# A change to a kernel

A Trainium2 kernel in raw Bass. Each change is traced through the code before it is run; then its result is given, and at the end why.

## The inputs

The reference program's inputs, by name, type and shape:

~~~text
x: float32 [16, 128, 256]
ctx_2048: float32 [16, 128, 256]
mask_BxSx4224_bf0: bool [16, 128, 528]
L0_xattn_wq: float32 [256, 256]
L0_xattn_wk: float32 [256, 256]
L0_xattn_wv: float32 [256, 256]
L0_xattn_wo: float32 [256, 256]
L0_ffn_wa: float32 [256, 16]
L0_ffn_rg: float32 [16, 256, 128]
L0_ffn_rgb: float32 [16, 128]
L0_ffn_rw1: float32 [16, 256, 128]
L0_ffn_rb1: float32 [16, 128]
L0_ffn_rw2: float32 [16, 128, 256]
L0_ffn_rb2: float32 [16, 256]
L0_ffn_sg: float32 [2, 256, 128]
L0_ffn_sgb: float32 [2, 128]
L0_ffn_sw1: float32 [2, 256, 128]
L0_ffn_sb1: float32 [2, 128]
L0_ffn_sw2: float32 [2, 128, 256]
L0_ffn_sb2: float32 [2, 256]
L1_xattn_Wq: float32 [128, 128]
L1_xattn_bq: float32 [128]
L1_xattn_Wk: float32 [32, 128]
L1_xattn_bk: float32 [32]
L1_xattn_Wv: float32 [32, 128]
L1_xattn_bv: float32 [32]
L1_xattn_Wo: float32 [128, 128]
L1_xattn_bo: float32 [128]
L1_ffn_W_up: float32 [1024, 256]
L1_ffn_W_gate: float32 [1024, 256]
L1_ffn_W_down: float32 [256, 1024]
~~~

## The kernel

This version passes the check below. Parts that the changes do not touch are left out, as marked.

~~~python
from contextlib import ExitStack
import numpy as np
import concourse.bass as bass
from concourse import mybir
ALU = mybir.AluOpType
ACT = mybir.ActivationFunctionType
AX = mybir.AxisListType
F32 = mybir.dt.float32
BF16 = mybir.dt.bfloat16
F16 = mybir.dt.float16
U32 = mybir.dt.uint32
I32 = mybir.dt.int32
P = 128
B = 16
D = 256
DB = D // P
GB = 4
NG = B // GB
TOK = GB * P
E = 16
ES = 18
# ... lines 22 to 25 left out
KV = 4
HD = P // H
T = D
# ... lines 29 to 38 left out
EW = 6 * D
BLOCKS = 2 * B + E
PAIRS = BLOCKS // 2
SLOTS = BLOCKS * P
REGION = (B + 1) * P
SHARED_FIRST = 10
UNITS = [("shared", n // 2, n % 2) for n in range(SHARED_FIRST)]
UNITS += [("routed", n, 0) for n in range(PAIRS)]
UNITS += [("shared", n // 2, n % 2) for n in range(SHARED_FIRST, B)]
LATE = SHARED_FIRST + PAIRS
AHEAD = 2
# ... lines 50 to 63 left out
def stage_of(what, i):
    if i >= LATE:
        return what + "5"
    return "downr" if what == "down" and UNITS[i][0] == "routed" else what
PAIRS_C = GB // 2
# ... lines 69 to 74 stand in the diff
def scores():
    at, t = [], 0
    for s in range(STEPS + 2):
        room = 0 if pauses(s) else STEPS if s > STEPS else min(2, max(0, s - 2 - t))
        at.append(list(range(t, min(t + room, STEPS))))
        t += len(at[-1])
    return at
# ... lines 82 to 91 stand in the diff
        later += [("q", g + 1)] if g + 1 < NG else []
        later += [("xt2", g - 1)] if g else []
        later += [("at", g)]
        later += [("k", g + 1)] if g + 1 < NG else []
        later += [("scales",)] if g == 0 else []
        later += [("route", g - 1), ("gates", g - 1)] if g else []
        later += [("o", g)]
        later += [("rows0", g + 2)] if g + 2 < NG else []
# ... lines 100 to 121 stand in the diff
    p = [("xt2", 3), ("route", 3), ("gates", 3), ("rank", 3), ("hidden", 0), ("split", 0), ("spot", 3),
         ("hidden", 1), ("split", 1), ("raw", 0), ("scatter", 8), ("high", 8)]
    p += [("scatter", t) for t in range(9, B)] + [("ct", 0)]
    for i in range(len(UNITS)):
        p += [("down", i)]
        if i + 2 < len(UNITS):
            p += [("hidden", i + 2)]
        p += [("evict", i)]
# ... lines 130 to 140 stand in the diff
    if g + 1 < NG:
        t = GB * (g + 1)
        if o == 1:
            for n in range(GB):
                side[n] += [("combine", t + n)]
# ... lines 146 to 153 stand in the diff
        if o == 4:
            side[0] += [("q1r", t + 1)]
            side[1] += [("q1", t + 2)]
            side[2] += [("q1r", t + 2)]
# ... lines 158 to 192 left out
def attention():
    p, flushed, last = [], set(), -1
    for s, steps in enumerate(scores()):
        going, side = s < STEPS, around(s)
# ... lines 197 to 233 left out
def tiles_of(piece):
# ... lines 235 to 241 left out
    if what in ("route", "rank", "turned", "total"):
        return [(what, n, "main", 1, 1)]
    if what == "starts":
        return [(what, n, "main", 1, 2)]
# ... lines 246 to 252 stand in the diff
    if what == "down":
        return [(stage_of("down", n), n, "st" if n >= LATE else "main", 1, 1)]
    if what == "ct":
# ... lines 256 to 281 left out
        self.bank, self.full, self.empty, self.parts, self.after, self.counter = {}, {}, {}, {}, {}, {}
        owner, at, filled, emptied = {}, dict.fromkeys(RINGS, 0), {}, {}
# ... lines 284 to 296 left out
        self.stages = list(emptied)
# ... lines 298 to 310 left out
def build(nc, a):
    with ExitStack() as ctx:
        def sb(name, shape, dt=F32):
            return ctx.enter_context(nc.sbuf_tensor(name, shape, dt))
        def sem(name):
            return ctx.enter_context(nc.semaphore(name))
        def sems(name, n):
            return [sem(f"{name}{k}") for k in range(n)]
        def part(region, at, size, dt=F32):
            v = region[:, at:at + size]
            return v if dt == F32 else v.bitcast(dt)
# ... lines 322 to 324 left out
        raw = part(wqkvo, 0, 2048)
# ... lines 326 to 329 left out
        wk1, wk1r, wv1 = sb("wk1", [P, KV * HD]), sb("wk1r", [P, KV * HD]), sb("wv1", [P, KV * HD])
        bq1, bk1, bv1 = sb("bq1", [P, 2]), sb("bk1", [P, 2]), sb("bv1", [P, KV * HD])
        wo1, bo1 = sb("wo1", [P, P]), sb("bo1", [P, 1])
        rope = sb("rope", [P, 4, T])
# ... lines 334 to 345 left out
        wsum, wscale, half, ffn_c = sb("wsum", [P, 3, 2]), sb("wscale", [P, 3]), sb("half", [P, 3, 2]), sb("ffn_c", [P, 4])
# ... lines 347 to 363 left out
        posf, pos = sb("posf", [P, 2 * B]), sb("pos", [P, 2 * B], U32)
        need, blocks_of, blocks_row = sb("need", [E, E]), sb("blocks_of", [E, 1]), sb("blocks_row", [E, E])
        total = sb("total", [E, 1])
# ... lines 367 to 377 left out
        rows = part(xrow, 0, 4096, F16).rearrange("p (b k) -> p b k", b=B)
        tmp = sb("tmp", [P, 1536])
        scaled = part(tmp, 0, 1536).rearrange("p (n e k) -> p n e k", n=2, e=3)
        RW = sb("RW", [P, ES * EW // 2])
# ... lines 382 to 384 left out
        RS = sb("RS", [P, 16384])
# ... lines 386 to 389 left out
        v_sb = [part(RS, 4096 + 1024 * k, 1024).rearrange("p (b k) -> p b k", b=GB) for k in range(2)]
        atT = [part(RS, 6144 + 1024 * k, 1024).rearrange("p (a b c) -> p a b c", a=GB, b=DB) for k in range(2)]
        xn1 = [part(RS, 6144 + 1024 * k, 1024).rearrange("p (b k) -> p b k", b=GB) for k in range(2)]
# ... lines 393 to 400 stand in the diff
        yhi, ylo = (part(RS, 4096 + 256 * k, 256, F16).rearrange("p (n k) -> p n k", n=2) for k in range(2))
        yo = part(RS, 4608, 512 * YO_SLOTS).rearrange("p (n b k) -> p n b k", n=YO_SLOTS, b=2)
        tpos = part(RS, 6144, 1024, F16)
# ... lines 404 to 418 left out
        QS = [part(r, at, 4096, BF16).rearrange("p (b h k) -> p b h k", b=PAIRS_C, h=H) for r, at in ((xrow, 0), (RW, 4096))]
        KS = [part(r, at, 1024, BF16).rearrange("p (b h k) -> p b h k", b=PAIRS_C, h=KV) for r, at in ((tmp, 0), (RS, 15360))]
        WS = [part(RS, 8192 + 768 * k, 768, F16) for k in range(2 * WS_SLOTS)]
# ... lines 422 to 427 stand in the diff
        ys = nc.dram_tensor("expert_scratch", [SLOTS, D], F32, kind="Internal").ap()
        kd = nc.dram_tensor("k_scratch", [NG, TERMS, GB, HD, KV, T], BF16, kind="Internal").ap()
        qd = nc.dram_tensor("q_scratch", [B, TERMS, P, T], BF16, kind="Internal").ap()
        ud = nc.dram_tensor("inv_scratch", [B // 2, KV, KV, 2, T], F32, kind="Internal").ap()
        filled = {name: sem(f"filled_{name}") for name in sorted(set(RING.counter.values()))}
        emptied = {st: sem(f"emptied_{st}") for st in RING.stages}
        x_in, ctx_in, ctxT_in = sems("x_in", NG), sems("ctx_in", 2), sems("ctxT_in", 2)
        w_attn0, w_attn0v, w_small = sem("w_attn0"), sem("w_attn0v"), sem("w_small")
        w_queries = sem("w_queries")
        w_chunk = sems("w_chunk", CHUNKS)
        consts, zeroed, pads = sem("consts"), sem("zeroed"), sem("pads")
        mags_done, mags_full, scale_step = sem("mags_done"), sem("mags_full"), sem("scale_step")
        w_scaled, w_high, w_low = sem("w_scaled"), sem("w_high"), sem("w_low")
        ln_stats, ln_mv, ln_rstd, ln_done = (sems(n, 2) for n in ("ln_stats", "ln_mv", "ln_rstd", "ln_done"))
        neg_max, sums_inv = sem("neg_max"), sem("sums_inv")
        row_hi, row_lo, base_sum = sem("row_hi"), sem("row_lo"), sem("base_sum")
        k_step, k_split = sem("k_step"), sem("k_split")
# ... lines 445 to 451 stand in the diff
        y_stored = sems("y_stored", YO_SLOTS)
        raw_in, abs_sums = sem("raw_in"), sem("abs_sums")
        quant_step, tern_done, ffn_consts = sem("quant_step"), sem("tern_done"), sem("ffn_consts")
        y_back, combined = sems("y_back", PAIRS_C), sem("combined")
        q_step, q_split = sems("q_step", 2), sems("q_split", 2)
        q_stacked, k_stacked = sems("q_stacked", GB), sem("k_stacked")
        q_stored = sems("q_stored", 2)
        m_stacked = sems("m_stacked", 4)
        weighted = sem("weighted")
        nd_in, sums_in = sems("nd_in", PAIRS_C), sems("sums_in", PAIRS_C)
        den_inv, inv_stored, normed = sem("den_inv"), sem("inv_stored"), sem("normed")
        x_hi, h_hi, h_lo = sem("x_hi"), sem("h_hi"), sem("h_lo")
        stored = sem("stored")
        block = ctx.enter_context(nc.Block())
        def tile(stage, n, banks=1):
            at = RING.bank[stage, n]
            return ps[:, at, :] if banks == 1 else ps[:, at:at + banks, :].rearrange("p a b -> p (a b)")
        def full(stage, n):
            return filled[RING.counter[stage]], RING.full[stage, n]
        def empty(stage, n, done=None):
            return emptied[stage], RING.empty[stage, n] - (0 if done is None else RING.parts[stage, n] - done)
        def norm(n, g, count=1):
            return (n // 2 * NG + g) * count
        def split_queries(eng, n):
            g, j = divmod(n, GB)
            eng.tensor_tensor(q_rot[:, j, :], qr[:, 0, j % 2, :], qr[:, 1, j % 2, :], ALU.add).then_inc(q_step[j % 2], 1)
            eng.wait_ge(q_step[j % 2], 4 * (n // 2) + 1)
# ... lines 479 to 482 left out
            eng.tensor_tensor(qres[:, j, :], q_rot[:, j, :], qsplit[:, j, 0, :], ALU.subtract).then_inc(q_step[j % 2], 1)
# ... lines 484 to 486 left out
            eng.tensor_tensor(qsplit[:, j, 2, :], qres[:, j, :], qsplit[:, j, 1, :], ALU.subtract).then_inc(q_split[j % 2], 1)
# ... lines 488 to 492 left out
        def _(sp):
# ... lines 494 to 496 left out
            def load_ctxT(g):
                for eb in range(DB):
                    sp.dma_start(kcat[g % 2][:, eb, :, 0, :], a["ctxT"][GB * g:GB * g + GB, eb].rearrange("b p k -> p b k"))\
                        .then_inc(ctxT_in[g % 2], 16)
            def load_ctx(g):
                sp.dma_start(ctx_sb[g % 2], a["ctx"][GB * g:GB * g + GB].rearrange("b s d -> s b d")).then_inc(ctx_in[g % 2], 16)
# ... lines 503 to 526 left out
            sp.dma_start(bv1[:], a["bv1"].broadcast_to([P, KV * HD])).then_inc(w_small, 16)
# ... lines 528 to 534 left out
            sp.dma_start(iota_e[:], a["iota"].broadcast_to([P, E])).then_inc(w_small, 16)
# ... lines 536 to 538 left out
            def load_rows(l):
# ... lines 540 to 542 left out
                    last = LAST_USER[l - XT_SLOTS]
                    sp.wait_ge(*full(stage_of("up", last), last))
                if kind == "shared":
                    sp.wait_ge(xd_stored[n // 2], 16)
# ... lines 547 to 553 stand in the diff
                    _, from_rows[n] = nc.values_load_multi_w_load_instructions(
                        from_of[0:1, 2 * n:2 * n + 4], engines=[mybir.EngineType.SP], min_val=0, max_val=E * REGION - P,
                        skip_runtime_bounds_check_because="a block ends in its expert's region and begins there or in the zeros ahead of it; it is 0 where no expert holds it")
                for b in range(2):
                    first = from_rows[n - n % 2][2 * (n % 2) + b]
                    sp.dma_start_transpose(XT[slot][:, :, b * P:(b + 1) * P], xs[bass.ds(first, P), :]).then_inc(xt_in[slot], 16)
            def first_routed_rows():
                for l in range(SHARED_FIRST // 2, SHARED_FIRST // 2 + XT_SLOTS):
                    load_rows(l)
            def load_raw(n):
# ... lines 564 to 567 left out
                sp.dma_start(raw, a[("wup", "wgate", "wdown")[n]]).then_inc(raw_in, 16)
            def at(g):
# ... lines 570 to 572 left out
                if g == 0:
                    for c in range(3, 6):
                        load_chunk(c)
                    for dst, src in ((wq1, "wq1"), (wq1r, "wq1r"), (bq1, "bq1"), (bo1, "bo1")):
                        sp.dma_start(dst[:], a[src]).then_inc(w_queries, 16)
                    for q in range(KV):
                        sp.dma_start(wo1[32 * q:32 * q + 32, :], a["wo1"].rearrange("(r q h) e -> q r h e", r=HD, q=KV)[q])\
                            .then_inc(w_queries, 16)
# ... lines 581 to 599 stand in the diff
                for l, user in LAST_USER.items():
                    if user == i and i >= SHARED_FIRST and l + XT_SLOTS < len(LOADS):
                        load_rows(l + XT_SLOTS)
            def evict(i):
                kind, n, _ = UNITS[i]
                if kind == "routed":
                    sp.wait_ge(*empty("downr", i))
                    sp.dma_start(ys[2 * P * n:2 * P * (n + 1), :].rearrange("(b p) k -> p b k", p=P), yo[:, n % YO_SLOTS, :, :])\
                        .then_inc(y_stored[n % YO_SLOTS], 16)
            def keys(g):
# ... lines 610 to 618 stand in the diff
                for i in range(2):
                    if g < 2:
                        at = 64 * i + ROWS
                        sp.dma_start(KS[g][at:at + 2, :, :, :].rearrange("r b h (x k) -> r (b h x) k", k=P),
# ... lines 623 to 627 left out
            def q1(n):
# ... lines 629 to 631 left out
                if g >= 2:
                    sp.wait_ge(*full("st", 4 * (SPG * (g - 1) - 1) + 3))
# ... lines 634 to 657 left out
            def take(t):
# ... lines 659 to 670 left out
            def inverses(n):
# ... lines 672 to 676 left out
                    sp.wait_ge(normed, 2 * (n - 2) + 2)
                for q in range(KV):
                    sp.dma_start(den[32 * q:32 * q + 32, 2 * p:2 * p + 2, :].rearrange("r i k -> r (i k)"),
                                 ud[n, q].rearrange("(o h) i k -> o h (i k)", o=1).broadcast_to([HD, KV, 2 * T])).then_inc(nd_in[p], 16)
# ... lines 681 to 687 stand in the diff
                    does[what](*n)
            sp.wait_ge(stored, 16 * NG)
        @block.gpsimd
        def _(pool):
# ... lines 692 to 705 left out
            def normalise(n, g):
                k, group = n % 2, slice(GB * g, GB * g + GB)
                pool.wait_ge(ln_mv[k], norm(n, g + 1))
                pool.tensor_scalar(var[k][:, group], mv[k][:, group, 1], LN_EPS, None, ALU.add).then_inc(ln_rstd[k], 1)
# ... lines 710 to 726 left out
            def rows1(g):
                normalise(1, g)
                group = acc[:, GB * g:GB * g + GB, :].rearrange("p b k -> p (b k)")
                pool.wait_ge(ln_done[1], GB * (g + 1))
                pool.tensor_tensor(group, group, xn1[g % 2].rearrange("p b k -> p (b k)"), ALU.add).then_inc(base_sum, 1)
            def split_keys(g):
# ... lines 733 to 748 stand in the diff
            def high(n):
                c = CHUNK_ORDER[n]
                third, m = divmod(c, 3)
# ... lines 752 to 756 left out
            def scatter(t):
                pool.wait_ge(spotted, t // GB + 1)
                pool.wait_ge(row_lo, t // GB + 1)
                for n in (2 * t, 2 * t + 1):
                    pool.indirect_dma_start(xs, bass.IndirectOffsetOnAxis(spot[:, n:n + 1], 0), rows[:, t, :], None)\
                        .then_inc(scattered, 16)
            def gather(n):
                if n >= 2:
                    pool.wait_ge(combined, 2 * (2 * n - 2))
                else:
                    pool.wait_ge(placed, 1)
                    for k in range(YO_SLOTS):
                        pool.wait_ge(y_stored[k], 16 * ((PAIRS - 1 - k) // YO_SLOTS + 1))
# ... lines 770 to 773 left out
            def rows2(n):
                pair = slice(2 * n, 2 * n + 2)
                pool.wait_ge(ln_mv[0], NG + n + 1)
                pool.tensor_scalar(var[0][:, pair], mv[0][:, pair, 1], LN_EPS, None, ALU.add).then_inc(ln_rstd[0], 1)
                pool.wait_ge(ln_rstd[0], 2 * (NG + n + 1) - 1)
                pool.tensor_tensor(rstd[0][:, pair], var[0][:, pair], minus_half[:, 0:2], ALU.pow).then_inc(ln_rstd[0], 1)
                if n >= 2:
                    pool.wait_ge(ln_rstd[0], 2 * (NG + n + 1))
# ... lines 782 to 787 left out
            def q1(n):
                if n not in DVE_SPLITS:
                    pool.wait_ge(*empty("q1", n))
# ... lines 791 to 793 left out
            def ffn(n):
# ... lines 795 to 798 left out
                pool.tensor_tensor(hlo[:, e, :], h_sb[:, e % 2, :], hhi[:, e, :], ALU.subtract).then_inc(h_lo, 1)
            does = dict(rows0=rows0, rows1=rows1, split_keys=split_keys, scales=scales, high=high, scatter=scatter, gather=gather,
# ... lines 801 to 807 left out
        def _(act):
# ... lines 809 to 828 left out
                    act.activation(atT[g % 2][:, 2 * n:2 * n + 2, :, :].rearrange("p a b c -> p (a b c)"), tile("at", 2 * g + n),
                                   ACT.Copy).then_inc(emptied["at"], 1)
            def rows1(g):
                act.wait_ge(ln_done[1], GB * (g + 1))
                act.activation(rows[:, GB * g:GB * g + GB, 0:D], xn1[g % 2], ACT.Copy, scale=X_SCALE).then_inc(row_hi, 1)
# ... lines 834 to 843 left out
            def high(n):
# ... lines 845 to 854 left out
            def hidden(i):
# ... lines 856 to 862 left out
                for b in range(RING.parts[gate, i]):
                    at = slice(0, 2 * P) if kind == "shared" else slice(b * P, (b + 1) * P)
                    if kind == "routed" and n == 0:
                        act.wait_ge(*empty("blocks", 0))
# ... lines 867 to 869 left out
            def split(i):
                act.wait_ge(*empty(stage_of("up", i), i))
                if i >= 2:
                    act.wait_ge(*full(stage_of("down", i - 2), i - 2))
                act.activation(yhi[:, i % 2, :], y_sb[:, i % 2, :], ACT.Copy, scale=fac[:, 4:5]).then_inc(y_hi, 1)
            def evict(i):
# ... lines 876 to 882 left out
            def ct(g):
                act.wait_ge(*full("ct", g))
                if g >= 2:
                    last = UNITS.index(("shared", 2 * (g - 2) + 1, 1))
                    act.wait_ge(*full(stage_of("down", last), last))
                else:
                    act.wait_ge(*full("route", NG - 1))
                    act.wait_ge(scale_step, SCALE_STEPS)
                act.activation(combT[g % 2], tile("ct", g)[0:ES, :], ACT.Copy, scale=fac[0:ES, 5:6]).then_inc(emptied["ct"], 1)
            def magnitudes(n):
                act.wait_ge(raw_in, 16 * (n + 1))
                act.activation(tern[n][:], raw, ACT.Abs, accum_out=wsum[:, n, 0:1]).then_inc(abs_sums, 1)
            def st(n):
                act.wait_ge(*full("st", n))
# ... lines 897 to 899 left out
                act.activation(PT[:, k, :, :].rearrange("p i k -> p (i k)"), tile("st", n, 2), ACT.Exp, scale=float(HD) ** -0.5)\
                    .then_inc(emptied["st"], 1)
            def take(t):
# ... lines 903 to 912 left out
            def stack(n):
                g, r = divmod(n, 4)
                for i in range(2):
                    for k, rest in enumerate((mhi, mlo)):
                        act.wait_ge(*empty("mt", n, k + 1))
                        row = 64 * i + ROWS + k
                        act.dma_start(QS[g % 2][row:row + 1, r // 2, 8 * (r % 2):8 * (r % 2) + 8, :].rearrange("r h k -> r (h k)"),
                                      rest[16 * i:16 * i + 16, r, :]).then_inc(m_stacked[r], 16)
# ... lines 921 to 942 left out
            does = dict(xt=xt, q=q, s=s, at=at, rows1=rows1, xt2=xt2, route=route, high=high, hidden=hidden, split=split,
                        evict=evict, ct=ct, abs=magnitudes, st=st, take=take, stack=stack, xt4=xt4, ffn=ffn)
# ... lines 945 to 948 left out
        def _(pe):
            def done(i, stage):
                i.then_inc(filled[RING.counter[stage]], 1)
            def mm(out, lhsT, rhs, first=True, last=True):
                return pe.matmul(out, lhsT, rhs, start=first, stop=last)
            def room(stage, n):
                for before in RING.after[stage, n]:
                    pe.wait_ge(*empty(*before))
# ... lines 957 to 981 left out
            def s(g):
                pe.wait_ge(*empty("q", 2 * g + 1))
                pe.wait_ge(*empty("k", 2 * g + 1))
                pe.wait_ge(ctxT_in[g % 2], 16 * DB * (g // 2 + 1))
# ... lines 986 to 1002 left out
            def pt(g):
# ... lines 1004 to 1008 left out
                            i = pe.transpose(tile("pt", 2 * g + n)[:, (j % 2) * D + kb * P:(j % 2) * D + (kb + 1) * P],
                                             pr[g % 2][:, j, kb * P:(kb + 1) * P], ident[:])
                    done(i, "pt")
            def at(g):
                pe.wait_ge(ctx_in[g % 2], 16 * (g // 2 + 1))
                pe.wait_ge(*empty("v", 2 * g + 1))
                for n in range(2):
                    room("at", 2 * g + n)
                    pe.wait_ge(*empty("pt", 2 * g + n))
# ... lines 1018 to 1020 left out
                                i = mm(tile("at", 2 * g + n)[:, (j % 2) * D + d * P:(j % 2) * D + (d + 1) * P],
                                       w[:, j, d * P:(d + 1) * P], prT[g % 2][:, j, kb, :], kb == 0, kb == 1)
                    done(i, "at")
            def o(g):
                for n in range(2):
                    room("o", 2 * g + n)
                    pe.wait_ge(*empty("at", 2 * g + n))
                    for j in (2 * n, 2 * n + 1):
                        for d in range(DB):
                            i = mm(tile("o", 2 * g + n)[:, (j % 2) * D:(j % 2 + 1) * D], atT[g % 2][:, j, d, :], wo0[:, d, :],
                                   d == 0, d == DB - 1)
                    done(i, "o")
# ... lines 1033 to 1049 stand in the diff
                if g == 0:
                    pe.wait_ge(w_small, 16 * 11)
                pe.wait_ge(*empty("xt2", 2 * g + 1))
                room("route", g)
# ... lines 1054 to 1070 left out
            def turned():
# ... lines 1072 to 1074 left out
                    i = pe.transpose(tile("turned", 0)[0:ES, n * P:(n + 1) * P], x[:], ident[:])
# ... lines 1076 to 1078 left out
                done(mm(tile("total", 0)[0:E, 0:1], cum[:, NG, :], ones[:, 0:1]), "total")
# ... lines 1080 to 1084 left out
            def blocks():
                room("blocks", 0)
                pe.wait_ge(sort_step, OWNERS)
                pe.wait_ge(*empty("turned", 0))
                mm(tile("blocks", 0)[0:1, 2 * BLOCKS:3 * BLOCKS], expert_row[:], owner[:])
                mm(tile("blocks", 0)[0:1, 3 * BLOCKS:4 * BLOCKS], ones16[:, 0:1], held[:])
                for n in range(2):
                    i = mm(tile("blocks", 0)[:, n * BLOCKS:(n + 1) * BLOCKS], biasT[0:E, n * P:(n + 1) * P], owner[:])
                done(i, "blocks")
            def tails():
# ... lines 1095 to 1097 left out
            def ahead(i):
# ... lines 1099 to 1103 left out
                if kind == "routed":
                    pe.wait_ge(w_copied, 2 * n + 2)
# ... lines 1106 to 1124 left out
            def down(i):
# ... lines 1126 to 1130 left out
                if biased:
                    pe.wait_ge(*empty("ct", n // 2))
# ... lines 1133 to 1141 left out
            def ct(g):
# ... lines 1143 to 1147 left out
                    i = pe.transpose(tile("ct", g)[0:ES, j * P:(j + 1) * P], comb[:, GB * g + j, :], ident[:])
                done(i, "ct")
            def totals_of_weights(n):
                room("wsum5", n)
                pe.wait_ge(abs_sums, n + 1)
                done(mm(tile("wsum5", n)[:, 0:1], ones_f[:], wsum[:, n, 0:1]), "wsum5")
            def q1(n):
# ... lines 1155 to 1161 stand in the diff
                done(i, "q1")
            def maxima(n):
                t, hh = divmod(n, KV)
                g, r = divmod(t, SPG)
# ... lines 1166 to 1184 left out
            def st(n):
# ... lines 1186 to 1188 left out
                kb, hf = divmod(k, 2)
# ... lines 1190 to 1194 left out
                    last = mm(tile("st", n, 2)[:, i * 512:(i + 1) * 512], KS[g % 2][rows50, p, kv, kb * P:(kb + 1) * P],
                              QS[g % 2][rows50, p, KV * kv + 2 * hf:KV * kv + 2 * hf + 2, :].rearrange("r h k -> r (h k)"))
                done(last, "st")
            def pv(n):
                t, kb = divmod(n, 2)
                g, r = divmod(t, SPG)
# ... lines 1201 to 1208 stand in the diff
                    for hh in range(KV):
                        last = mm(tile("pv", t)[32 * hh:32 * hh + 32, i * T:(i + 1) * T], Vs[:, at:at + 32],
                                  PT[:, 2 * kb + hh // 2, i, (hh % 2) * T:(hh % 2 + 1) * T],
                                  kb == 0 and i == 0, kb == 1 and i == 1)
# ... lines 1213 to 1247 left out
            does = dict(xt=xt, q=q, k=k, s=s, v=v, pt=pt, at=at, o=o, kv1=kv1, xt2=xt2, route=route, rank=rank, turned=turned,
                        total=totals, starts=starts, blocks=blocks, tails=tails, ahead=ahead, hidden=hidden, down=down, ct=ct, wsum=totals_of_weights, q1=q1,
# ... lines 1250 to 1255 left out
        def _(dve):
# ... lines 1257 to 1296 left out
            def pt(g):
                for n in range(2):
                    dve.wait_ge(*full("pt", 2 * g + n))
                    dve.tensor_copy(prT[g % 2][:, 2 * n:2 * n + 2, :, :].rearrange("p a b c -> p (a b c)"), tile("pt", 2 * g + n))\
                        .then_inc(emptied["pt"], 1)
# ... lines 1302 to 1315 left out
            def rows1(g):
# ... lines 1317 to 1319 left out
                dve.scalar_tensor_tensor(out=rows[:, GB * g:GB * g + GB, D:2 * D], in0=xn1[g % 2], scalar=X_SCALE,
                                         in1=rows[:, GB * g:GB * g + GB, 0:D], op0=ALU.mult, op1=ALU.subtract).then_inc(row_lo, 1)
# ... lines 1322 to 1358 left out
            def kv1(g):
                if g == 0:
                    dve.wait_ge(w_small, 16 * 11)
# ... lines 1362 to 1377 stand in the diff
                def step(i):
                    steps[0] += 1
                    i.then_inc(gate_step, 1)
# ... lines 1381 to 1387 left out
                dve.tensor_tensor(psum2[:], top[:, :, 0:1], top[:, :, 1:2], ALU.add).then_inc(gate_step, 1)
# ... lines 1389 to 1395 left out
                dve.tensor_tensor(topw[:, group, :], top[:, :, 0:2], pinv[:].broadcast_to([P, GB, 2]), ALU.mult).then_inc(gate_step, 1)
# ... lines 1397 to 1405 left out
                dve.tensor_reduce(cnt_sum[:], cnt[:, group, :].rearrange("p b e -> p e b"), AX.X, ALU.add).then_inc(gate_step, 1)
# ... lines 1407 to 1410 left out
                else:
                    dve.wait_ge(counted, g)
                    dve.tensor_tensor(cum[:, g + 1, :], cum[:, g, :], cnt_sum[:], ALU.add).then_inc(counted, 1)
                dve.tensor_tensor(comb[:, group, 0:E], weighed[:, :, 0, :], weighed[:, :, 1, :], ALU.add).then_inc(gate_step, 1)
                steps[0] += 1
                assert steps[0] == GATE_STEPS * (g + 1)
            def spots(g):
                dve.wait_ge(*full("rank", g))
                at = places[:, GB * g:GB * g + GB, :]
                dve.tensor_tensor(at, tile("rank", g)[:, 0:GB * E].rearrange("p (b e) -> p b e", b=GB),
                                  region[:].rearrange("p (o e) -> p o e", o=1).broadcast_to([P, GB, E]), ALU.add).then_inc(emptied["rank"], 1)
# ... lines 1422 to 1430 left out
            def turned():
                dve.wait_ge(*full("turned", 0))
                dve.wait_ge(base_sum, NG)
                dve.tensor_copy(biasT, tile("turned", 0)[0:ES, 0:2 * P]).then_inc(emptied["turned"], 1)
            def totals():
                dve.wait_ge(*full("total", 0))
                dve.tensor_copy(total[:], tile("total", 0)[0:E, 0:1]).then_inc(emptied["total"], 1)
                dve.wait_ge(*empty("total", 0))
# ... lines 1439 to 1441 left out
            def starts():
                dve.wait_ge(*full("starts", 0))
                dve.tensor_copy(start_of[:], tile("starts", 0)[0:E, E:E + 1]).then_inc(emptied["starts"], 1)
                dve.tensor_tensor(moved[:], tile("starts", 0)[:, 0:E], region[:], ALU.subtract).then_inc(emptied["starts"], 1)
                dve.wait_ge(*empty("starts", 0))
                dve.tensor_scalar(begun[:], block_no[:], start_of[:, 0:1], None, ALU.is_ge).then_inc(sort_step, 1)
                dve.tensor_tensor(end_of[:], start_of[:], blocks_of[:], ALU.add).then_inc(sort_step, 1)
                sort(STARTS + 3, dve.tensor_scalar(ahead_of[:], start_of[:], 1.0, None, ALU.subtract))
                dve.tensor_scalar(held[:], block_no[:], ahead_of[:, 0:1], float(P), ALU.subtract, ALU.mult).then_inc(sort_step, 1)
# ... lines 1451 to 1454 left out
            def tails():
# ... lines 1456 to 1462 left out
            def positions():
                dve.wait_ge(*full("tails5", 0))
                dve.wait_ge(spotted, NG)
# ... lines 1466 to 1479 left out
                dve.tensor_copy(pos[:], posf[:]).then_inc(placed, 1)
            def blocks():
                dve.wait_ge(*full("blocks", 0))
                dve.tensor_copy(row_of[:], tile("blocks", 0)[0:1, 2 * BLOCKS:3 * BLOCKS]).then_inc(emptied["blocks"], 1)
                dve.tensor_copy(from_of[:], tile("blocks", 0)[0:1, 3 * BLOCKS:4 * BLOCKS]).then_inc(emptied["blocks"], 1)
                dve.tensor_copy(bias_of[:], tile("blocks", 0)[:, 0:2 * BLOCKS]).then_inc(emptied["blocks"], 1)
                for n in range(2):
                    copy_weights(n)
            def hidden(i):
# ... lines 1489 to 1493 left out
                for b in range(RING.parts[up, i]):
# ... lines 1495 to 1497 left out
                    dve.scalar_tensor_tensor(out=y_sb[:, i % 2, at], in0=tile(up, i)[:, at], scalar=bias, in1=g_sb[:, i % 2, at],
                                             op0=ALU.add, op1=ALU.mult).then_inc(emptied[up], 1)
            rows_of = {}
            def copy_weights(n):
                if n % 2 == 0:
                    if n == 0:
                        dve.wait_ge(*empty("blocks", 0, 1))
                        dve.wait_ge(w_low, 2 * CHUNKS)
                        dve.wait_ge(*full("route", NG - 1))
# ... lines 1507 to 1512 left out
                for b in range(2):
                    dve.tensor_copy(WS[2 * (n % WS_SLOTS) + b], W[:, bass.ds(held[2 * (n % 2) + b], EW)]).then_inc(w_copied, 1)
            def split(i):
                dve.wait_ge(y_hi, i + 1)
                dve.scalar_tensor_tensor(out=ylo[:, i % 2, :], in0=y_sb[:, i % 2, :], scalar=fac[:, 4:5], in1=yhi[:, i % 2, :],
                                         op0=ALU.mult, op1=ALU.subtract).then_inc(y_lo, 1)
                if UNITS[i][0] == "routed" and UNITS[i][1] + 2 < PAIRS:
                    copy_weights(UNITS[i][1] + 2)
            def evict(i):
# ... lines 1522 to 1542 left out
            def quant(n, k):
# ... lines 1544 to 1552 left out
                dve.scalar_tensor_tensor(out=tern[n][:, some], in0=raw[:, some], scalar=half[:, n, 1:2], in1=tpos[:, some], op0=ALU.is_lt,
                                         op1=ALU.subtract).then_inc(tern_done, 1)
# ... lines 1555 to 1589 left out
            def q1(n):
# ... lines 1591 to 1595 left out
                    dve.scalar_tensor_tensor(out=qr[:, r, j % 2, :], in0=tile("q1", n)[:, r * T:(r + 1) * T], scalar=bq1[:, r:r + 1],
                                             in1=rope[:, r, :], op0=ALU.add, op1=ALU.mult).then_inc(emptied["q1"], 1)
# ... lines 1598 to 1657 left out
            does = dict(rows0=rows0, k=k, s=s, v=v, pt=pt, o=o, rows1=rows1, mags=magnitudes, scales=scales, kv1=kv1, gates=gates,
                        spot=spots, turned=turned, total=totals, starts=starts, blocks=blocks, tails=tails, pos=positions, hidden=hidden, split=split,
                        evict=evict, wsum=total_of_weights, quant=quant, combine=combine, rows2=rows2, q1r=q1, max=maxima, mt=mt, inv=inverses, o1s=o1, rows4=rows4,
# ... lines 1661 to 1664 left out
def layouts(i):
# ... lines 1666 to 1668 left out
    turned = np.roll(heads, -(HD // 2), axis=1).T.reshape(-1)
# ... lines 1670 to 1676 left out
    return {
# ... lines 1678 to 1687 left out
        "bk1": f(np.tile(np.stack([bk[k_by_d], bk[k_turned]], axis=1), (GB, 1))),
# ... lines 1689 to 1703 left out
~~~

## The check

Each version is built for the chip and then run in the instruction-level simulator with its race detector on. The run must end, and the outputs must be finite and agree with the reference within bounds. A version can fail by a data race, a semaphore race, a deadlock, NaN or inf, wrong values, a read of memory that it has not written, or a refusal by the build. The simulator fills memory that was never written with NaN and refuses most reads of bytes that still belong to an earlier tile.

## Change 1, to the kernel above

~~~diff
--- before.py
+++ after.py
@@ -69,6 +69,7 @@
 SPG = PAIRS_C * KV
 DVE_SPLITS = (0, 1, 3)
 STEPS = NG * SPG
+KEY_STEPS = {1: 1, 6: 2, 7: 3}
 def pauses(s):
     g, o = divmod(s, SPG)
     return o == SPG - 1 and 1 <= g <= NG - 2 or o == 0 and 2 <= g <= NG - 1
@@ -82,10 +83,10 @@
 def front():
     p = [("rows0", 0), ("xt", 0), ("q", 0), ("rows0", 1), ("mags", 0), ("k", 0), ("mags", 1), ("mags", 2), ("s", 0), ("mags", 3)]
     mags = {(0, "v"): (4,), (0, "pt"): (5, 6), (0, "q"): (7, 8)}
-    high = {(0, "kv1"): (0,), (1, "pt"): (1,), (1, "k"): (2,), (1, "kv1"): (3,), (2, "pt"): (4,), (2, "k"): (5,), (3, "pt"): (6,),
+    high = {(0, "kv1"): (0,), (1, "pt"): (1,), (1, "k"): (2,), (1, "rows1"): (3,), (2, "pt"): (4,), (2, "k"): (5,), (3, "pt"): (6,),
             (3, "route"): (7,)}
-    sent = {(2, "pt"): (0,), (2, "k"): (1, 2), (2, "kv1"): (3,), (3, "pt"): (4,), (3, "at"): (5,), (3, "gates"): (6,),
-            (3, "split_keys"): (7,)}
+    sent = {(2, "pt"): (0,), (2, "k"): (1, 2), (2, "rows1"): (3,), (3, "pt"): (4,), (3, "at"): (5,), (3, "gates"): (6,),
+            (3, "rowsout"): (7,)}
     for g in range(NG):
         later = [("xt", g + 1)] if g + 1 < NG else []
         later += [("v", g), ("pt", g)]
@@ -100,22 +101,23 @@
         later += [("s", g + 1)] if g + 1 < NG else []
         ranked = [("rank", g - 1)] if g else []
         if g + 1 < NG:
-            later += [("rows1", g), ("kv1", g), ("split_keys", g)] + ranked
+            later += [("rows1", g)] + ([] if g else [("kv1", g), ("split_keys", g)]) + [("rowsout", g)] + ranked
         else:
-            later += [("kv1", g)] + ranked + [("ahead", n) for n in range(AHEAD)] + [("rows1", g), ("split_keys", g)]
+            later += ranked + [("ahead", n) for n in range(AHEAD)] + [("rows1", g), ("rowsout", g)]
         later += [("spot", g - 1)] if g else []
         for piece in later:
             p += [piece] + [("mags", n) for n in mags.get((g, piece[0]), ())] + [("high", n) for n in high.get((g, piece[0]), ())]
             p += [("scatter", t) for t in sent.get((g, piece[0]), ())]
     return p
 def experts():
-    among = {0: [("turned",), ("total",)], 1: [("starts",), ("keys", 0)], 2: [("blocks",), ("rowsin",)], 3: [("ct", 1)], 4: [("abs", 0)], 5: [("wsum", 0)], 6: [("ct", 2), ("tails",)],
-             7: [("pos",)], 18: [("raw", 1)], 20: [("abs", 1), ("ct", 3)], 22: [("wsum", 1)], 30: [("raw", 2)]}
+    among = {0: [("turned",), ("total",)], 1: [("starts",), ("keys", 0)], 2: [("blocks",), ("rowsin",)], 3: [("ct", 1)], 4: [("abs", 0)], 5: [("tails",), ("wsum", 0)], 6: [("ct", 2), ("pos",)],
+             18: [("raw", 1)], 20: [("abs", 1), ("ct", 3)], 22: [("wsum", 1)], 30: [("raw", 2)]}
     for k in range(QUARTERS):
         among[12 + 2 * k] = [("quant", 0, k)] + among.get(12 + 2 * k, [])
         among[24 + 2 * k] = [("quant", 1, k)] + among.get(24 + 2 * k, [])
     among[LATE - 1] = [("gather", 0), ("abs", 2)]
     among[LATE] = [("wsum", 2)]
+    among[LATE + 1] = [("ctx2", 1), ("ctx2", 2)]
     among[LATE + 2] = [("combine", 0), ("combine", 1), ("rows2", 0), ("gather", 1)]
     among[LATE + 3] = [("q1", 0), ("q1", 1), ("q1r", 0), ("q1r", 1)]
     among[LATE + 4] = [("combine", 2), ("combine", 3), ("rows2", 1)]
@@ -130,11 +132,14 @@
         if i + 2 < len(UNITS):
             p += [("split", i + 2)]
         p += among.get(i, [])
-    p += [("q1", 2), ("q1", 3), ("q1r", 2), ("q1r", 3), ("gather", 2), ("gather", 3)]
+    p += [("q1", 2), ("q1", 3), ("q1r", 2), ("q1r", 3), ("gather", 2), ("gather", 3), ("ctx2", 3)]
     return p
 def around(s):
     g, o = divmod(s, SPG)
     side = [[], [], [], []]
+    if s in KEY_STEPS:
+        side[0] += [("kv1", KEY_STEPS[s])]
+        side[1] += [("split_keys", KEY_STEPS[s])]
     if g == 0 and o in (2, 3):
         for k in range(2):
             side[2 + k] += [("quant", 2, 2 * (o - 2) + k)]
@@ -146,8 +151,9 @@
             side[2] += [("rows2", t // 2)]
         if o == 2:
             side[0] += [("rows2", t // 2 + 1)]
+        if o == (3 if g else 4):
+            side[0] += [("keys", g + 1)]
         if o == 3:
-            side[0] += [("keys", g + 1)]
             side[1] += [("q1", t)]
             side[2] += [("q1r", t)]
             side[3] += [("q1", t + 1)]
@@ -246,7 +252,7 @@
     if what == "blocks":
         return [(what, n, "main", 1, 3)]
     if what == "kv1":
-        return [("k1", n, "main", 1, 2), ("v1", n, "main", 1, 1)]
+        return [("kv15", n, "st", 2, 3)] if n else [("k1", n, "main", 1, 2), ("v1", n, "main", 1, 1)]
     if what == "ahead" or what == "hidden" and n >= AHEAD:
         parts = 2 if UNITS[n][0] == "routed" else 1
         return [(stage_of(m, n), n, "st" if n >= LATE else "main", 1, parts) for m in ("gate", "up")]
@@ -393,8 +399,8 @@
         kcat = [part(RS, 8192 + 2048 * k, 2048).rearrange("p (e b c k) -> p e b c k", e=DB, b=GB, c=2) for k in range(2)]
         ctx_sb = [part(RS, 12288 + 1024 * k, 1024).rearrange("p (b k) -> p b k", b=GB) for k in range(2)]
         xnT2 = part(RS, 14336, 1024).rearrange("p (a b) -> p a b", a=DB)
-        kr = part(RS, 15360, 768).rearrange("p (a b) -> p a b", a=3)
-        kres = part(RS, 16128, 256)
+        kr, kres = [part(RS, 15360, 512).rearrange("p (a b) -> p a b", a=2)], [part(RS, 16128, 256)]
+        k_rot = [part(RS, 15872, 256)]
         XT = [part(RS, 512 * k, 512, F16).rearrange("p (c n) -> p c n", c=4) for k in range(XT_SLOTS)]
         g_sb = part(RS, 3072, 512).rearrange("p (n k) -> p n k", n=2)
         y_sb = part(RS, 3584, 512).rearrange("p (n k) -> p n k", n=2)
@@ -422,6 +428,10 @@
         yk = part(RW, 8192, 2048).rearrange("p (b n k) -> p b n k", b=GB, n=2)
         hhi = part(RW, 10240, 2048, F16).rearrange("p (e k) -> p e k", e=EB)
         xn4 = part(RW, 12288, 1024).rearrange("p (b k) -> p b k", b=GB)
+        ctx2 = {g: part(RW, 10240 + 1024 * (g - 1), 1024).rearrange("p (b k) -> p b k", b=GB) for g in range(1, NG)}
+        kr.append(part(RS, 14848, 512).rearrange("p (a b) -> p a b", a=2))
+        k_rot.append(part(RW, 13312, 256))
+        kres.append(part(RW, 13568, 256))
         ps = ctx.enter_context(nc.psum_tensor("ps", [P, BANKS, 512], F32))
         xd = nc.dram_tensor("rows_scratch", [B * P, 2 * D], F16, kind="Internal").ap()
         xs = nc.dram_tensor("sorted_scratch", [E * REGION, 2 * D], F16, kind="Internal").ap()
@@ -445,7 +455,7 @@
         gate_step, counted = sem("gate_step"), sem("counted")
         sort_step, spotted, placed = sem("sort_step"), sem("spotted"), sem("placed")
         k_stored, xd_stored = sems("k_stored", NG), sems("xd_stored", NG)
-        xs_zeroed, scattered = sem("xs_zeroed"), sem("scattered")
+        scattered = sem("scattered")
         xt_in = sems("xt_in", XT_SLOTS)
         y_hi, y_lo = sem("y_hi"), sem("y_lo")
         w_copied = sem("w_copied")
@@ -547,7 +557,7 @@
                     sp.dma_start_transpose(XT[slot], xd[2 * P * n:2 * P * (n + 1), :]).then_inc(xt_in[slot], 16)
                     return
                 if n == 0:
-                    sp.wait_ge(xs_zeroed, 16)
+                    sp.wait_ge(w_queries, 16 * 9)
                     sp.wait_ge(scattered, 16 * 2 * B)
                     sp.wait_ge(*empty("blocks", 0, 2))
                 if n % 2 == 0:
@@ -581,19 +591,27 @@
                 if g == 1:
                     sp.wait_ge(zeroed, 4)
                     sp.dma_start(xs.rearrange("(e r) k -> r e k", e=E)[0:P], part(zero, 0, 256, F16).rearrange("p (o k) -> p o k", o=1)
-                                 .broadcast_to([P, E, 2 * D])).then_inc(xs_zeroed, 16)
-            def split_keys(g):
+                                 .broadcast_to([P, E, 2 * D])).then_inc(w_queries, 16)
+            def rows_out(g):
                 if g == NG - 1:
                     sp.wait_ge(*full("at", 2 * g + 1))
                     for l in range(SHARED_FIRST // 2):
                         load_rows(l)
                 if g + 2 < NG:
-                    sp.wait_ge(*full("v1", g))
+                    if g == 0:
+                        sp.wait_ge(*full("v1", 0))
                     sp.wait_ge(*full("at", 2 * g + 1))
                     load_ctx(g + 2)
                 sp.wait_ge(row_lo, g + 1)
                 sp.dma_start(xd[TOK * g:TOK * (g + 1), :].rearrange("(n p) k -> p n k", p=P), rows[:, GB * g:GB * g + GB, :])\
                     .then_inc(xd_stored[g], 16)
+            def load_ctx_again(g):
+                if g == NG - 1:
+                    sp.wait_ge(*full("down5", len(UNITS) - 1))
+                else:
+                    sp.wait_ge(w_copied, 2 * PAIRS)
+                sp.dma_start(ctx2[g], a["ctx"][GB * g:GB * g + GB].rearrange("b s d -> s b d")).then_inc(ctx_in[g % 2], 16)
+            def split_keys(g):
                 sp.wait_ge(k_split, g + 1)
                 sp.dma_start(kd[g].rearrange("t b d h k -> (b d h) t k"), ksplit[:, g % 2, :, :]).then_inc(k_stored[g], 16)
             def down(i):
@@ -610,9 +628,7 @@
                 sp.wait_ge(k_stored[g], 16)
                 if g >= 2:
                     sp.wait_ge(*full("st", 4 * (SPG * (g - 1) - 1) + 3))
-                elif g:
-                    sp.wait_ge(k_split, NG)
-                else:
+                elif g == 0:
                     sp.wait_ge(w_low, 2 * CHUNKS)
                 if g:
                     sp.wait_ge(*full("smax", 64 * (g - 1)))
@@ -681,7 +697,7 @@
             def down4(g):
                 sp.wait_ge(*empty("down4", 2 * g + 1))
                 sp.dma_start(a["out"][GB * g:GB * g + GB].rearrange("b s d -> s b d"), acc[:, GB * g:GB * g + GB, :]).then_inc(stored, 16)
-            does = dict(at=at, split_keys=split_keys, rowsin=first_routed_rows, raw=load_raw, down=down, evict=evict, keys=keys, q1r=q1, take=take,
+            does = dict(at=at, rowsout=rows_out, ctx2=load_ctx_again, split_keys=split_keys, rowsin=first_routed_rows, raw=load_raw, down=down, evict=evict, keys=keys, q1r=q1, take=take,
                         inv=inverses, down4s=down4)
             for what, *n in PIECES:
                 if what in does:
@@ -733,16 +749,20 @@
                 if g >= 2:
                     pool.wait_ge(k_stored[g - 2], 16)
                 terms = ksplit[:, g % 2, :, :]
-                pool.wait_ge(*empty("k1", g))
-                pool.tensor_tensor(kr[:, 2, :], kr[:, 0, :], kr[:, 1, :], ALU.add).then_inc(k_step, 1)
+                parts, turned, rest = (x[min(g, 1)] for x in (kr, k_rot, kres))
+                if g:
+                    pool.wait_ge(*empty("kv15", g, 2))
+                else:
+                    pool.wait_ge(*empty("k1", g))
+                pool.tensor_tensor(turned, parts[:, 0, :], parts[:, 1, :], ALU.add).then_inc(k_step, 1)
                 pool.wait_ge(k_step, 4 * g + 1)
-                pool.tensor_copy(terms[:, 0, :], kr[:, 2, :]).then_inc(k_step, 1)
+                pool.tensor_copy(terms[:, 0, :], turned).then_inc(k_step, 1)
                 pool.wait_ge(k_step, 4 * g + 2)
-                pool.tensor_tensor(kres, kr[:, 2, :], terms[:, 0, :], ALU.subtract).then_inc(k_step, 1)
+                pool.tensor_tensor(rest, turned, terms[:, 0, :], ALU.subtract).then_inc(k_step, 1)
                 pool.wait_ge(k_step, 4 * g + 3)
-                pool.tensor_copy(terms[:, 1, :], kres).then_inc(k_step, 1)
+                pool.tensor_copy(terms[:, 1, :], rest).then_inc(k_step, 1)
                 pool.wait_ge(k_step, 4 * g + 4)
-                pool.tensor_tensor(terms[:, 2, :], kres, terms[:, 1, :], ALU.subtract).then_inc(k_split, 1)
+                pool.tensor_tensor(terms[:, 2, :], rest, terms[:, 1, :], ALU.subtract).then_inc(k_split, 1)
             def scales():
                 pool.wait_ge(mags_done, 12)
                 pool.partition_all_reduce(mags_all[:], mags6[:], P, bass.bass_isa.ReduceOp.max).then_inc(mags_full, 1)
@@ -1033,17 +1053,23 @@
             def kv1(g):
                 if g == 0:
                     pe.wait_ge(w_small, 16 * 11)
-                room("k1", g)
+                    room("k1", 0)
+                    rows, k1, v1 = ctx_sb[0], tile("k1", 0), tile("v1", 0)
+                else:
+                    pe.wait_ge(ctx_in[g % 2], 16 * (NG // 2 + (g + 1) // 2))
+                    room("kv15", g)
+                    rows, k1, v1 = ctx2[g], tile("kv15", g, 2), tile("kv15", g, 2)[:, 2 * T:]
                 for r, w in enumerate((wk1, wk1r)):
                     for j in range(GB):
-                        i = mm(tile("k1", g)[32 * j:32 * j + 32, r * T:(r + 1) * T], w[:], ctx_sb[g % 2][:, j, :])
-                done(i, "k1")
-                room("v1", g)
+                        i = mm(k1[32 * j:32 * j + 32, r * T:(r + 1) * T], w[:], rows[:, j, :])
+                if g == 0:
+                    done(i, "k1")
+                    room("v1", 0)
                 for j in range(GB):
                     for kb in range(2):
                         n = 2 * j + kb
-                        i = mm(tile("v1", g)[:, 32 * n:32 * n + 32], ctx_sb[g % 2][:, j, kb * P:(kb + 1) * P], wv1[:])
-                done(i, "v1")
+                        i = mm(v1[:, 32 * n:32 * n + 32], rows[:, j, kb * P:(kb + 1) * P], wv1[:])
+                done(i, "kv15" if g else "v1")
             def xt2(g):
                 transposes("xt2", g, 1, xn1[g % 2])
             def route(g):
@@ -1155,7 +1181,7 @@
                 g, j = divmod(n, GB)
                 room("q1", n)
                 if n == 0:
-                    pe.wait_ge(w_queries, 16 * 8)
+                    pe.wait_ge(w_queries, 16 * 9)
                 pe.wait_ge(ln_done[0], norm(2, 0, GB) + n + 1)
                 for r, w in enumerate((wq1, wq1r)):
                     i = mm(tile("q1", n)[:, r * T:(r + 1) * T], w[:], xn3[:, j, :])
@@ -1201,8 +1227,8 @@
                 p, kv = divmod(r, KV)
                 if kb == 0:
                     room("pv", t)
-                if t == 0 and kb == 0:
-                    pe.wait_ge(*empty("v1", NG - 1))
+                if r == 0 and kb == 0:
+                    pe.wait_ge(*empty("kv15" if g else "v1", g))
                 pe.wait_ge(*empty("st", 4 * t + 2 * kb + 1))
                 for i in range(2):
                     at = ((2 * (GB * g + 2 * p + i) + kb) * KV + kv) * (HD + 1)
@@ -1362,16 +1388,18 @@
                     dve.wait_ge(pads, 2)
                 else:
                     dve.wait_ge(k_split, g)
-                dve.wait_ge(*full("k1", g))
+                stages = ("kv15", "kv15") if g else ("k1", "v1")
+                k1, v1 = (tile("kv15", g, 2), tile("kv15", g, 2)[:, 2 * T:]) if g else (tile("k1", 0), tile("v1", 0))
+                dve.wait_ge(*full(stages[0], g))
                 for r in range(2):
-                    dve.scalar_tensor_tensor(out=kr[:, r, :], in0=tile("k1", g)[:, r * T:(r + 1) * T], scalar=bk1[:, r:r + 1],
-                                             in1=rope[:, 2 + r, :], op0=ALU.add, op1=ALU.mult).then_inc(emptied["k1"], 1)
-                dve.wait_ge(*full("v1", g))
+                    dve.scalar_tensor_tensor(out=kr[min(g, 1)][:, r, :], in0=k1[:, r * T:(r + 1) * T], scalar=bk1[:, r:r + 1],
+                                             in1=rope[:, 2 + r, :], op0=ALU.add, op1=ALU.mult).then_inc(emptied[stages[0]], 1)
+                dve.wait_ge(*full(stages[1], g))
                 values = Vs[:, 0:B * 2 * KV * (HD + 1)].rearrange("p (n h c) -> p n h c", h=KV, c=HD + 1)
                 dve.tensor_tensor(values[:, 8 * g:8 * g + 8, :, 0:HD],
-                                  tile("v1", g)[:, 0:8 * 32].rearrange("p (n h d) -> p n h d", n=8, h=KV),
+                                  v1[:, 0:8 * 32].rearrange("p (n h d) -> p n h d", n=8, h=KV),
                                   bv1[:].rearrange("p (o h d) -> p o h d", o=1, h=KV).broadcast_to([P, 8, KV, HD]), ALU.add)\
-                    .then_inc(emptied["v1"], 1)
+                    .then_inc(emptied[stages[1]], 1)
             def gates(g):
                 steps = [GATE_STEPS * g]
                 group = slice(GB * g, GB * g + GB)
~~~

### Trace

1. The hunks in order.
- `KEY_STEPS` is new: s=1, 6 and 7 run groups 1, 2 and 3.
- `front()` keeps `kv1`/`split_keys` for g=0 only and adds `rowsout`.
- `experts()` shifts `tails`/`pos`, and adds `ctx2` 1 and 2 at LATE+1 and `ctx2` 3 at the end.
- `around()` adds the late key work and puts `keys(1)` at o=4.
- `tiles_of` gives kv15 two st banks and three parts.
- Buffers: `kr`, `k_rot` and `kres` become lists; `ctx2` is new in RW.
- `xs_zeroed` is folded into `w_queries` (8 becomes 9).
- SP: `split_keys` is split in two, `load_ctx_again` is new, and the `k_split` wait leaves `keys`.
- Pool, PE and DVE: `split_keys`, `kv1`, the `pv` wait and the DVE `kv1` follow the new names.

2. Sizes. RW has ES*EW/2 = 18*1536/2 = 13824 floats. `ctx2` takes 10240–11264, 11264–12288 and 12288–13312; `k_rot[1]` takes 13312–13568 and `kres[1]` 13568–13824. The end meets the buffer's end exactly, so nothing is out of bounds. `kr[1]` takes RS 14848–15360, which ends where KS[1] begins.

3. Do the reloads hit live weights? Routed experts 0–15 use RW 0–12288. `ctx2` 1 and 2 lie under that line and wait `w_copied, 2 * PAIRS`, that is 48, after which routed units read WS. `ctx2` 3 is in the shared weights 12288–13824 and waits for `down5` of the last unit, 39. PE completes matmuls in order, so the earlier readers are done. `k_rot[1]` and `kres[1]` are first written after `empty("kv15", 1, 2)`, which follows the PE's `kv1(1)`, itself after every down. The overlap is closed.

4. Do later tenants arrive too early? `hhi` covers `ctx2` 1 and 2, and `xn4` covers `ctx2` 3. The last `kv1` is at s=7, inside group 0. The FFN of any group needs that group's attention output from PE, and step 8 is the first after group 0, so PE has passed kv1(3). The printed data flow supports this, though the writers' waits are in lines left out.

5. `kr[1]` lies in the second half of `xnT2`. Its reader is `route` on PE in front and the early experts; DVE writes `kr[1]` only after `full("kv15", 1)`, later on PE. RS names in lines 404–418 are not printed, and nothing can be claimed of them.

6. PSUM shape. In kv15, k1 is 4 row strips by 512 columns, bank one. v1 starts at column 512, bank two, 256 columns. Each matmul stays in one bank and is complete alone, so `first_mm` clearing bits harms no open sum. DVE increments 2+1 = 3, as declared. Pool's `empty(..., 2)` asks for two of the three, which are both k halves.

7. `pv`: at r=0 of group g it waits for all of kv15 g, and V of g=1 is written at s=1. Does DVE writing values 8g..8g+7 race with `pv` of group 0? The blocks are disjoint by index, but the 32-column reads of `pv` for group 0's last block run into block 8; those steps come after DVE's `kv1(1)` has emptied its st banks, for which PE waits. This closes.

8. Keys. SP stores `kd[1]` from the s=1 piece, after `k_split` ≥ 2. `keys(1)` at s=4 waits `k_stored[1]`, which follows that split, so group 0's `kr[0]`, `k_rot[0]` and `kres[0]` in KS[1]'s space were read earlier on Pool, and the chained `k_step` waits cover them. The removed `k_split, NG` is no longer needed, since groups 1–3 use other bytes. `kd[2]` comes at s=6 and `keys(2)` at s=11; there is no cycle. The `ksplit` slot for g=3 waits `k_stored[1]`.

9. `rows_out`: at g=0 it waits `v1` 0, which PE issues just before; at g=1 it needs only `at`. `ctx_sb[1]`'s reader is then only `at` and earlier PE work, so `load_ctx(3)` is safe. `load_ctx(2)` waits for both readers.

10. `w_queries`: 4 + KV(4) + 1 zero fill = 9 DMAs, and both printed waits ask for 16*9, the total. No intermediate value is used in the printed lines.

11. `ctx_in` counts. Slot 1 receives g=1 (16), g=3 (32), `ctx2` 1 (48) and `ctx2` 3 (64). Slot 0 receives 16, 32, and `ctx2` 2 (48). PE waits 16*(2+(g+1)//2): 48 for g=1, 48 for g=2, 64 for g=3. The numbers agree. The question is whether 48 on slot 1 can only mean that `ctx2` 1 has landed.

12. SP issues `ctx2` 1 in LATE+1 = 35 and `ctx2` 3 after unit 39. Both do `.then_inc(ctx_in[g % 2], 16)` with g odd, the same semaphore. Before the third, SP waits only `full("down5", len(UNITS) - 1)`. That is a PE count, and no printed PE wait before `down5` 39 names `ctx_in[1]` at 48: the first is in `kv1(1)` at s=1, after the experts. So nothing printed orders the completion of `ctx2` 1 before the issue of `ctx2` 3.

13. Does sharing the SP queue save it? The Trainium skill's DMA page says a DMA's 16 comes from engines finishing independently, that completion is not FIFO per issuing engine, and that two DMAs in flight on one semaphore can pass a wait early. From 32, some increments of `ctx2` 1 plus some of `ctx2` 3 can make 48 while part of `ctx2` 1 is missing. PE would then read `ctx2[1]` before it has landed.

14. Contrast with the front loads: `load_ctx(3)` waits for `full("at", 3)`, and PE's `at(1)` had waited `ctx_in[1]` at 16, so those two increments are ordered. The reload has no such link. Slot 0 has one reload only and is clean; the wait of 64 for g=3 is the full total and is also clean.

15. Weighing. Buffers, PSUM, counts and piece order close on the printed lines, apart from hidden RS tenants. The unordered pair on `ctx_in[1]` stays open: the 48 wait in `kv1(1)` can be met by different DMAs. Real timing leaves several units between the two, so values would probably be right, but a detector that judges by order should flag the semaphore. The forecast is a semaphore race, met when `ctx2` 3 is issued or when PE waits for 48. The main doubt is an ordering wait in an SP line left out.

Verdict before the run: it fails with a semaphore race (chance of passing: 27 in 100).

### Result

The version failed with a semaphore race.

~~~text
SemaphoreRace: SP (I-624) increments semaphore 155:ctx_in1 from 48 to 64 and is not ordered after PE (I-4844)'s wait for it >= 48, which can be met by SP (I-588) (incremented it to 48) and also by this update: on hardware the wait may pass after either.
~~~

## Trying a fix

Steps 12 and 13 found it: SP (I-588) is the reload `ctx2` 1, SP (I-624) is `ctx2` 3, and PE (I-4844) is the wait for 48 in `kv1(1)`. SP must see `ctx_in[1]` at 48 before issuing `ctx2` 3; other printed reloads lack this slip.

~~~diff
--- before.py
+++ after.py
@@ -608,4 +608,5 @@
             def load_ctx_again(g):
                 if g == NG - 1:
+                    sp.wait_ge(ctx_in[g % 2], 16 * (NG // 2 + 1))
                     sp.wait_ge(*full("down5", len(UNITS) - 1))
                 else:
~~~

Before `ctx2` 3 only three loads raise `ctx_in[1]`, so 48 means that all have landed, and the step to 64 follows the increments that PE counts. SP issued all three earlier, so the new wait cannot close a cycle. No bytes or totals change. The remaining risk is a fault hidden behind this one, likely among the RS tenants in left-out lines or the reused RW bytes; a pass is still the likelier outcome. Chance of passing: 82 in 100.

The patched version passed the check.

The pass confirms the order that the new SP wait supplies: load 1, load 3 and `ctx2` 1 have landed before `ctx2` 3 is issued. It cures the fault and leaves the late key work in place; the patched version was not run on a chip. It gives up any overlap of `ctx2` 1 with `ctx2` 3, and holds SP's later pieces until 48. No other printed place needs mending.

## Why change 1 failed

The rule for DMA increments like these is that one which a wait does not count must be ordered after that wait, or after the increments that the wait counts. It comes from how a wait for at least a count works. The PE signal on which SP waited, `full("down5", len(UNITS) - 1)`, comes before `kv1(1)` and supplies neither. Before the change `ctx_in[1]` took the front loads alone, and load 3 came after PE's `at(1)` had waited for 16.

A chip is exposed too, by the DMA rule of step 13. Wrong values would need part of reload 1 still missing when reload 3 raises the count; the piece order puts about four units between the two, and this was not run.

The trace in hindsight. Step 12 decided it, with the counts of step 11: reload 3 was ordered neither after the wait for 48 nor after the landing of reload 1. Recounted: LATE is 34, the last unit 39, the slot 1 totals 16, 32, 48, 64, and the PE waits 48, 48, 64. The call that loads group 1 first is in left-out lines; the message's step from 48 to 64 bears the count out. Step 14's contrast with the front loads also holds.

Steps 4 and 5 rested partly on left-out lines (the writers of `hhi` and `xn4`, other RS names). The patched version keeps that layout and passes, which settles them for the simulator only. Step 15's doubt about an unseen SP wait is settled by the message: no such ordering existed.

To carry over. When a change adds increments to a semaphore, check against each wait that does not count a new increment that the increment is ordered after that wait, or after the increments which that wait counts. An engine signal given before that wait cannot supply the first order, and supplies the second only if it is itself ordered after those increments, even if every count adds up.
